# A change to a kernel

A Trainium2 kernel in raw Bass. Each change is traced through the code before it is run; then its result is given, and at the end why.

## The inputs

From the reference program:

~~~python
kernel_name = 'mk_xattn_ffn_d1_seqx_r8_f024b9'
~~~

The reference program's inputs, by name, type and shape:

~~~text
x: float32 [8, 256, 256]
ctx_512: float32 [8, 64, 64]
L0_xattn_Wq: float32 [256, 256]
L0_xattn_Wkv_expand: float32 [512, 64]
L0_xattn_Wout: float32 [256, 256]
L0_ffn_w1: float32 [1024, 256]
L0_ffn_g1: float32 [256]
L0_ffn_w2: float32 [1024, 256]
L0_ffn_g2: float32 [256]
L0_ffn_w3: float32 [256, 1024]
L0_ffn_g3: float32 [1024]
~~~

## The kernel

This version passes the check below. Parts that the changes do not touch are left out, as marked.

~~~python
import concourse.bass as bass
from concourse import mybir
from contextlib import ExitStack
fp32 = mybir.dt.float32
bf16 = mybir.dt.bfloat16
i16 = mybir.dt.int16
ALU = mybir.AluOpType
ACT = mybir.ActivationFunctionType
AX = mybir.AxisListType
P = 128
ROUND = 1.5 * 2.0 ** 23
INT_BIAS = 0x4080
MASKED = -1.0e36
CLIP = 1e-4
def need(engine, semaphore, value):
    if isinstance(value, int) and value <= 0:
        return
    engine.wait_ge(semaphore, value)
def build_program(nc, x_d, xT_d, ctxT_d, wqT_d, wkvT_d, woutT_d, w1T_d, g1_d, w2T_d, g2_d, w3T_d, g3_d, out_d):
    B, S, D = x_d.shape
    L, _, _, SK = ctxT_d.shape
    H = g3_d.shape[0]
    NH = 16
    HD = D // NH
    TB = S // P
    DC = D // P
    HC = H // P
    HPC = NH // DC
    PR = HPC // 2
    BD = TB * D
    NT = B * TB
    WN = H * D // P
    BLK = WN // P
    stack = ExitStack()
    with stack:
        def sb(name, shape, dt=fp32):
            return stack.enter_context(nc.sbuf_tensor(name, shape, dt))
        def bank(name, columns=512):
            return stack.enter_context(nc.psum_tensor(name, [P, columns], fp32))
        def sem(name):
            return stack.enter_context(nc.semaphore(name))
        x_sb = sb("x_sb", [P, NT * D])
        xT = sb("xT", [P, B, DC, S])
        w_in = sb("w_in", [P, 3 * WN])
        g12 = sb("g12", [P, 2, D])
        g3b = sb("g3b", [P, H])
        ident = sb("ident", [P, P])
# ... lines 48 to 65 left out
        neg_half = sb("neg_half", [P, NT])
# ... lines 67 to 83 left out
        w_ath = sb("w_ath", [P, 3])
        w_down = sb("w_down", [P, 1])
        wT = sb("wT", [P, 3 * WN], bf16)
        wide = bank("wide", 2048)
        bank4, bank5, bank6, bank7 = bank("bank4"), bank("bank5"), bank("bank6"), bank("bank7")
        halves = (bank6, bank7)
        down_banks, hT_banks = (bank4, bank7), (bank5, bank6)
# ... lines 91 to 104 left out
        pT_done, pT_ready, pv_done, rT_done, rT_ready, attnT_ready = map(sem, (
            "pT_done", "pT_ready", "pv_done", "rT_done", "rT_ready", "attnT_ready"))
# ... lines 107 to 109 left out
        ln_in, ln_out, ath_steps, ath_ready = map(sem, ("ln_in", "ln_out", "ath_steps", "ath_ready"))
        tanh_ready, tern_ready = sem("tanh_ready"), sem("tern_ready")
        AHEAD = 6
        def from_(b, first):
            return not isinstance(b, int) or b >= first
        def late(b):
            return isinstance(b, int) and AHEAD <= b < B
# ... lines 117 to 126 left out
        rms_eps = sb("rms_eps", [P, 1])
# ... lines 128 to 133 left out
        dq_x = sb("dq_x", [P, B * TB * 2])
        root_x = sb("root_x", [P, B * TB * 2])
        round_c = sb("round_c", [P, 2])
# ... lines 137 to 141 left out
        sum_sq = sb("sum_sq", [P, 2])
        c_h = sb("c_h", [P, 2, H])
        c_max = sb("c_max", [P, 2])
        r_h = sb("r_h", [P, 2])
        ms_h = sb("ms_h", [P, 2])
        bound_x = sb("bound_x", [P, B * TB * 2])
        bound_h = sb("bound_h", [P, 2])
        m_h = sb("m_h", [P, 2])
        rm_h = sb("rm_h", [P, 2])
        qs_h = sb("qs_h", [P, 2])
        dq_h = sb("dq_h", [P, 2])
        q_h = sb("q_h", [P, 2, H])
        hT = sb("hT", [P, 2, HC, P], bf16)
        y = sb("y", [P, 2, D])
        b_bn, b_stats, xc_ready, u_ready, b_ve, b_a, u_max_ready = map(sem, (
            "b_bn", "b_stats", "xc_ready", "u_ready", "b_ve", "b_a", "u_max_ready"))
        fbb_ready, mx_ready, rmx_ready, qsx_ready, dqx_ready, rootx_ready, boundx_ready = map(sem, (
            "fbb_ready", "mx_ready", "rmx_ready", "qsx_ready", "dqx_ready", "rootx_ready", "boundx_ready"))
        qx_ready, xT_done, xqT_ready = map(sem, ("qx_ready", "xT_done", "xqT_ready"))
        up1_done, up2_done, gate_ready, hh_ready, sq_ready, c_ready, cm_ready = map(sem, (
            "up1_done", "up2_done", "gate_ready", "hh_ready", "sq_ready", "c_ready", "cm_ready"))
        bound_ready, w_down_ready, ms_ready, r_ready, mh_ready, rmh_ready, qsh_ready, dqh_ready = map(sem, (
            "bound_ready", "w_down_ready", "ms_ready", "r_ready", "mh_ready", "rmh_ready", "qsh_ready", "dqh_ready"))
        qh_ready, hT_done, hT_ready, down_done, y_ready = map(sem, (
            "qh_ready", "hT_done", "hT_ready", "down_done", "y_ready"))
        stored = (sem("stored_even"), sem("stored_odd"))
        last_c_ready = sem("last_c_ready")
        def low_half(ap):
            return ap.bitcast(bf16).rearrange("p (n two) -> p n two", two=2)[:, :, 0]
        def schedule(engine, slot):
            for T in range(1, 3 * TB):
                slot(T, T % TB, T // TB)
            with engine.Fori(3, B - 2) as j:
                for t in range(TB):
                    slot(TB * j + t, t, j)
            for T in range(NT - 2 * TB, NT + 3):
                slot(T, T % TB, T // TB)
        def live_tile(T):
            return not isinstance(T, int) or 0 <= T < NT
        def last_tile(T):
            return isinstance(T, int) and T == NT - 1
        def tile_cols(b, t, n=D):
            return bass.ds(b * BD + t * D, n)
        with nc.Block() as block:
            @block.sync
            def _(sp):
                def load_x(b0, n):
                    return sp.dma_start(
                        x_sb[:, b0 * BD:(b0 + n) * BD].rearrange("p (n d) -> p n d", d=D),
                        x_d[b0:b0 + n].rearrange("b (t p) d -> p (b t) d", p=P))
                def load_xT(b0, n):
                    return sp.dma_start(xT[:, b0:b0 + n, :, :], xT_d[:, b0:b0 + n, :, :])
                load_xT(0, 1).then_inc(xT0_in, 16)
                sp.dma_start(ctxT[:], ctxT_d).then_inc(ctx_ld, 16)
                load_x(0, 1).then_inc(x0_in, 16)
                def load_w(i, w):
                    sp.dma_start(w_in[:, i * WN:(i + 1) * WN], w).then_inc(w_ld[i], 16)
                load_x(1, 2).then_inc(x12_in, 16)
                load_xT(1, 2).then_inc(xT12_in, 16)
                load_x(3, B - 3).then_inc(x_in, 16)
                for i, w in enumerate((w1T_d, w2T_d, w3T_d)):
                    load_w(i, w)
                sp.dma_start(woutT[:], woutT_d).then_inc(wout_ld, 16)
                load_xT(3, B - 3).then_inc(xT_in, 16)
                sp.dma_start(g12[:, 0, :], g1_d.partition_broadcast(P)).then_inc(g_ld, 16)
                sp.dma_start(g12[:, 1, :], g2_d.partition_broadcast(P)).then_inc(g_ld, 16)
                sp.dma_start(g3b[:], g3_d.partition_broadcast(P)).then_inc(g_ld, 16)
                def store(T, t):
                    need(sp, y_ready, T + 1)
                    sp.dma_start(out_d.rearrange("b s d -> (b s) d")[bass.ds(T * P, P), :],
                                 y[:, t, :]).then_inc(stored[t], 16)
                with sp.Fori(0, B) as j:
                    for t in range(TB):
                        store(TB * j + t, t)
                for t in range(TB):
                    sp.wait_ge(stored[t], 16 * B)
            @block.gpsimd
            def _(pool):
# ... lines 220 to 230 left out
                g.memset(round_c[:, 0:1], ROUND + INT_BIAS)
                g.memset(round_c[:, 1:2], -float(INT_BIAS))
                g.memset(ones[:], 1.0).then_inc(const_set, 1)
                pool.wait_ge(ones_set, 4)
                g.affine_select(out=ident[:], in_=ident[:], compare_op=ALU.is_equal, fill=0.0, base=0,
                                pattern=[[-1, P]], channel_multiplier=1).then_inc(ident_set, 1)
                g.affine_select(out=mask_h[:], in_=mask_h[:], compare_op=ALU.is_ge, fill=MASKED, base=0,
# ... lines 238 to 293 left out
                def log_branch():
# ... lines 295 to 299 left out
                    step(g.tensor_tensor(out=diff, in0=log, in1=diff, op=ALU.add))
                    g.tensor_scalar(w_ath[:], diff, 0.5 / 127, None, ALU.mult).then_inc(ath_ready, 1)
                    pool.wait_ge(ath_ready, 1)
                    g.tensor_scalar(w_down[:], w_ath[:, 2:3], CLIP / 127, None, ALU.mult).then_inc(w_down_ready, 1)
                def half_sums(b):
                    need(pool, sums_ready, b)
                    for t in range(TB):
                        need(pool, probs_ready, 2 * b + t + 1)
                        e = probs[:, t, :].rearrange("p (n h k) -> p n h k", h=2, k=SK // 2)
                        last = g.tensor_tensor(out=half_sum[:, t, :, :], in0=e[:, :, 0, :], in1=e[:, :, 1, :],
                                               op=ALU.add)
                    last.then_inc(half_ready, 1)
# ... lines 312 to 322 left out
                def token_scale(b):
                    need(pool, rmx_ready, b + 1)
                    need(pool, fbb_ready, b + 1)
                    need(pool, qx_ready, 2 * b)
                    for t in range(TB):
                        last = g.tensor_scalar(qs_x[:, t, :], rm_x[:, t, :], 127.0, fb_bound[:, t:t + 1], ALU.mult, ALU.min)
                    last.then_inc(qsx_ready, 1)
                def scaled(b):
                    need(pool, xc_ready, b + 1)
                    need(pool, qx_ready, 2 * b)
                    for t in range(TB):
                        last = g.tensor_tensor(out=u[:, t, :, :],
                                               in0=xc[:, t, :].unsqueeze(1).to_broadcast([P, 2, D]),
                                               in1=g12[:], op=ALU.mult)
                    last.then_inc(u_ready, 1)
                def iteration(j):
                    if from_(j, 3):
                        token_scale(j - 3)
                    if from_(j, 1):
                        values(j)
                    if from_(j, 2):
                        factor(j - 2)
                    if live(j + 2):
                        keys(j + 2)
                    if from_(j, 2):
                        scaled(j - 2)
                    if live(j + 1):
                        half_sums(j + 1)
                def gained(T, t):
                    need(pool, hh_ready, T + 1)
                    g.tensor_tensor(out=c_h[:, t, :], in0=hh[:, t, :], in1=g3b[:], op=ALU.mult).then_inc(c_ready, 1)
                def scales(T, t, b):
                    now, before = slice(t, t + 1), slice(1 - t, 2 - t)
                    if live_tile(T - 1):
                        need(pool, cm_ready, T)
                        need(pool, bound_ready, T)
                    if live_tile(T):
                        need(pool, sq_ready, T + 1)
                        g.tensor_tensor(out=ms_h[:, now], in0=sum_sq[:, now], in1=rms_eps[:],
                                        op=ALU.add).then_inc(ms_ready, 1)
                    if live_tile(T - 1):
                        g.tensor_scalar(m_h[:, before], c_max[:, before], bound_h[:, before], 127.0, ALU.mult,
                                        ALU.max).then_inc(mh_ready, 1)
                    if live_tile(T):
                        need(pool, ms_ready, T + 1)
                        g.tensor_tensor(out=r_h[:, now], in0=ms_h[:, now], in1=neg_half[:, 0:1],
                                        op=ALU.pow).then_inc(r_ready, 1)
                    if live_tile(T - 1):
                        need(pool, mh_ready, T)
                        need(pool, y_ready, T - 2)
                        g.tensor_tensor(out=dq_h[:, before], in0=m_h[:, before], in1=w_down[:],
                                        op=ALU.mult).then_inc(dqh_ready, 1)
                    if live_tile(T):
                        need(pool, r_ready, T + 1)
                        need(pool, boundx_ready, b + 1)
                        g.tensor_tensor(out=bound_h[:, now], in0=r_h[:, now], in1=bound_x[:, bass.ds(2 * T + 1, 1)],
                                        op=ALU.mult).then_inc(bound_ready, 1)
                def slot(T, t, b):
                    if live_tile(T) and not last_tile(T):
                        gained(T, t)
                    if t == 0 and late(b + AHEAD):
                        factor(b + AHEAD)
                        scaled(b + AHEAD)
                    scales(T, t, b)
                    if t == 1 and late(b + AHEAD):
                        token_scale(b + AHEAD)
                half_sums(0)
# ... lines 390 to 404 left out
                scaled(5)
                token_scale(5)
                slot(0, 0, 0)
                schedule(pool, slot)
            @block.tensor
            def _(pe):
                def transpose(out, in_, n=P):
                    return nc.tensor.matmul(out, in_, ident[0:n, 0:n], is_transpose=True, start=True, stop=True)
# ... lines 413 to 501 left out
                def transposed(bank_, q, n):
                    return nc.tensor.matmul(bank_[:].bitcast(bf16)[:, n * P:(n + 1) * P], low_half(q), ident_h[:],
                                            is_transpose=True, start=True, stop=True)
                def tokens_T(b, bank_):
                    need(pe, xqT_ready, b)
                    for t in range(TB):
                        need(pe, qx_ready, 2 * b + t + 1)
                        for w in range(2):
                            for c in range(DC):
                                last = transposed(bank_, q_x[:, t, w, c * P:(c + 1) * P], (t * 2 + w) * DC + c)
                    last.then_inc(xT_done, 1)
# ... lines 513 to 516 left out
                def iteration(j):
                    if live(j + 1):
                        scores(j + 1)
                    if j == 0:
                        pe.wait_ge(v_set, 2)
                    probs_T(j, 0)
                    if j == 0:
                        values_of(6, bank5)
                    if from_(j, 3):
                        need(pe, rT_ready, j)
                        tokens_T(j - 3, bank5)
                    if from_(j, 1):
                        project(j - 1)
                    probs_T(j, 1)
                    if j == 0:
                        pe.wait_ge(v_set, 4)
                    if j == 1:
                        weight_sum()
                        pe.wait_ge(ws_ready, 1)
                    if from_(j, 3):
                        need(pe, xqT_ready, j - 2)
                    if live(j + 2):
                        query(j + 2)
                    weigh(j)
                    recip_T(j)
# ... lines 542 to 548 left out
                def xqT_cols(T, n):
                    return xqT[:].rearrange("p t n k -> p (t n k)")[:, bass.ds((T * 2 * DC + n) * P, P)]
                def up(T, t, b, w):
                    if w == 0:
                        need(pe, xqT_ready, b + 1)
                        need(pe, gate_ready, T)
                    else:
                        need(pe, hh_ready, T)
                    w_cols = wT[:, w * WN:(w + 1) * WN].rearrange("p (c h) -> p c h", c=DC)
                    for n in range(H // 512):
                        for c in range(DC):
                            last = nc.tensor.matmul(wide[:, (w * 2 + n) * 512:(w * 2 + n + 1) * 512],
                                                    xqT_cols(T, w * DC + c), w_cols[:, c, n * 512:(n + 1) * 512],
                                                    start=(c == 0), stop=(c == DC - 1))
                    last.then_inc((up1_done, up2_done)[w], 1)
                def hidden_T(T, t):
                    need(pe, qh_ready, T + 1)
                    need(pe, hT_ready, T - 1)
                    for n in range(HC):
                        last = transposed(hT_banks[t], q_h[:, t, n * P:(n + 1) * P], n)
                    last.then_inc(hT_done, 1)
                def down(T, t):
                    need(pe, hT_ready, T + 1)
                    if isinstance(T, int) and T in (1, 3):
                        pe.wait_ge(xqT_ready, AHEAD + 1 + T // 2)
                    need(pe, y_ready, T - 1)
                    w_cols = wT[:, 2 * WN:3 * WN].rearrange("p (n d) -> p n d", d=D)
                    for n in range(HC):
                        last = nc.tensor.matmul(down_banks[t][:, 0:D], hT[:, t, n, :], w_cols[:, n, :],
                                                start=(n == 0), stop=(n == HC - 1))
                    last.then_inc(down_done, 1)
                def slot(T, t, b):
                    if live_tile(T + 1):
                        up(T + 1, 1 - t, b + t, 1)
                    if live_tile(T + 2):
                        up(T + 2, t, b + 1, 0)
                    if live_tile(T - 2):
                        down(T - 2, t)
                    if live_tile(T - 1):
                        hidden_T(T - 1, 1 - t)
                    if t == 0 and late(b + AHEAD - 1) and b > 0:
                        need(pe, y_ready, 2 * (b - 1))
                        tokens_T(b + AHEAD - 1, bank7)
                need(pe, shifted, 2 * B)
                up(0, 0, 0, 0)
                up(0, 0, 0, 1)
# ... lines 595 to 601 left out
                slot(0, 0, 0)
                project(7)
                tokens_T(5, bank7)
                need(pe, bank4_free, B)
                schedule(pe, slot)
            @block.scalar
            def _(act):
                a = nc.scalar
# ... lines 610 to 618 left out
                def recip_widen(b):
                    need(act, recip_ready, b + 1)
                    a.copy(recip_w[:].rearrange("p t (n d) -> p (t n) d", d=HD),
                           recip[:].rearrange("p t n -> p (t n)").unsqueeze(2).to_broadcast(
                               [P, TB * NH, HD])).then_inc(recip_wide, 1)
                def recip_T_copy(b):
                    need(act, rT_done, b + 1)
                    a.copy(recipT[:].rearrange("p c s -> p (c s)"), bank5[:]).then_inc(rT_ready, 1)
# ... lines 627 to 655 left out
                def quantise(b):
                    need(act, u_ready, b + 1)
                    need(act, qsx_ready, b + 1)
                    need(act, xT_done, b)
                    for t in range(TB):
                        for w in range(2):
                            last = a.activation(q_x[:, t, w, :], u[:, t, w, :], ACT.Identity,
                                                scale=qs_x[:, t, w:w + 1], bias=round_c[:, 0:1])
                        last.then_inc(qx_ready, 1)
                def tokens_T_copy(b, bank_):
                    need(act, xT_done, b + 1)
                    n = TB * 2 * DC * P
                    a.activation(xqT[:].rearrange("p t n k -> p (t n k)")[:, bass.ds(b * n, n)], bank_[:].bitcast(i16),
                                 ACT.Identity, bias=round_c[:, 1:2]).then_inc(xqT_ready, 1)
                def iteration(j):
                    if from_(j, 2):
                        recip_T_copy(j - 1)
                    if from_(j, 3):
                        quantise(j - 3)
                    recip_widen(j)
                    probs_T_copy(j, 0)
                    if from_(j, 3):
                        tokens_T_copy(j - 3, bank5)
                    if live(j + 1):
                        exponentials(j + 1, 0)
                    probs_T_copy(j, 1)
                    if live(j + 1):
                        exponentials(j + 1, 1)
                    if live(j + 2):
                        query_copy(j + 2)
# ... lines 686 to 714 left out
                def square(T, t, b):
                    need(act, hh_ready, T + 1)
                    need(act, rootx_ready, b + 1)
                    a.activation(sq_junk[:, t, :], hh[:, t, :], ACT.Square, scale=root_x[:, bass.ds(2 * T + 1, 1)],
                                 accum_out=sum_sq[:, t:t + 1]).then_inc(sq_ready, 1)
                def hidden_T_copy(T, t):
                    need(act, hT_done, T + 1)
                    a.activation(hT[:, t, :, :].rearrange("p n k -> p (n k)"), hT_banks[t][:].bitcast(i16), ACT.Identity,
                                 bias=round_c[:, 1:2]).then_inc(hT_ready, 1)
                def slot(T, t, b):
                    if live_tile(T + 1):
                        silu(T + 1, 1 - t, b + t)
                    if live_tile(T):
                        square(T, t, b)
                    if t == 0 and late(b + AHEAD - 1) and b > 0:
                        quantise(b + AHEAD - 1)
                    if t == 1 and late(b + AHEAD - 1) and b > 0:
                        tokens_T_copy(b + AHEAD - 1, bank7)
                    if live_tile(T - 2):
                        hidden_T_copy(T - 2, t)
                recip_T_copy(5)
                quantise(3)
                recip_widen(6)
# ... lines 738 to 751 left out
                square(0, 0, 0)
                quantise(5)
                tokens_T_copy(5, bank7)
                schedule(act, slot)
            @block.vector
            def _(dve):
                v = nc.vector
# ... lines 759 to 791 left out
                def residual(b):
                    need(dve, wo_done, b + 1)
                    cols = bass.ds(b * BD, BD)
                    v.tensor_tensor(x_sb[:, cols], bank4[:], x_sb[:, cols], ALU.add).then_inc(bank4_free, 1)
                def ternary(i):
                    need(dve, tanh_ready, i + 1)
                    v.tensor_scalar(wT[:, i * WN:(i + 1) * WN], w_in[:, i * WN:(i + 1) * WN], ROUND, ROUND, ALU.add,
                                    ALU.subtract).then_inc(tern_ready, 1)
                dve.wait_ge(ident_set, 1)
                v.tensor_copy(ident_h[:], ident[:]).then_inc(cast_set, 1)
                dve.wait_ge(const_set, 3)
                v.tensor_reduce(out=half_of[:], in_=head_of[:].rearrange("p (r h) -> p h r", h=2), op=ALU.add,
                                axis=AX.X).then_inc(half_of_set, 1)
                dve.wait_ge(wq_summed, 1)
# ... lines 806 to 820 left out
                def measure_sum(b):
                    for t in range(TB):
                        v.bn_stats(fb_bn[:, t, :], x_sb[:, tile_cols(b, t)]).then_inc(b_bn, 1)
                    need(dve, b_bn, 2 * b + 2)
                def aggregate_sum(b):
                    for t in range(TB):
                        last = v.bn_aggr(fb_mv[:, t, :], fb_bn[:, t, :])
                    last.then_inc(b_stats, 1)
# ... lines 829 to 834 left out
                def token_max(b):
                    need(dve, u_ready, b + 1)
                    v.tensor_reduce(out=u_max[:, bass.ds(b * 2 * TB, 2 * TB)].rearrange("p (t w) -> p t w", w=2), in_=u[:],
                                    op=ALU.max, axis=AX.X, apply_absolute_value=True).then_inc(u_max_ready, 1)
# ... lines 839 to 843 left out
                def dequant(b, n):
                    dve.wait_ge(u_max_ready, b + n)
                    dve.wait_ge(b_a, b + n)
                    tiles, cols = slice(b * TB, (b + n) * TB), slice(b * 2 * TB, (b + n) * 2 * TB)
                    v.tensor_tensor(m_x[:, tiles, :], u_max[:, cols].rearrange("p (t w) -> p t w", w=2),
                                    fb_a[:, tiles].unsqueeze(2).to_broadcast([P, n * TB, 2]), ALU.mult).then_inc(mx_ready, n)
                    dve.wait_ge(mx_ready, b + n)
                    v.scalar_tensor_tensor(out=dq_x[:, cols].rearrange("p (t w) -> p t w", w=2), in0=m_x[:, tiles, :],
                                           scalar=CLIP, in1=w_ath[:, 0:2].unsqueeze(1).to_broadcast([P, n * TB, 2]),
                                           op0=ALU.max, op1=ALU.mult).then_inc(dqx_ready, n)
                    dve.wait_ge(dqx_ready, b + n)
                    v.tensor_scalar(root_x[:, cols], dq_x[:, cols], float(H) ** -0.5, None,
                                    ALU.mult).then_inc(rootx_ready, n)
                    v.tensor_scalar(bound_x[:, cols], dq_x[:, cols], 127 / CLIP, None,
                                    ALU.mult).then_inc(boundx_ready, n)
                def iteration(j):
                    front = from_(j, 2)
                    sums(j)
                    if from_(j, 1):
                        divide(j - 1)
                    maximum(j + 1, 0)
                    maximum(j + 1, 1)
                    shift(j + 1, 0)
                    if from_(j, 1):
                        residual(j - 1)
                        need(dve, bank4_free, j)
                    shift(j + 1, 1)
                    if isinstance(j, int) and j == B - 2:
                        divide(j)
                    if from_(j, 1):
                        measure_sum(j - 1)
                    if front:
                        token_max(j - 2)
                    elif from_(j, 1):
                        need(dve, b_bn, 2)
                    if from_(j, 1):
                        aggregate_sum(j - 1)
                        centre(j - 1)
                    if front:
                        token_recip(j - 2)
# ... lines 884 to 909 left out
                iteration(4)
                ternary(2)
                iteration(5)
                dve.wait_ge(ath_ready, 1)
                dequant(0, 4)
                iteration(6)
                def gated(T, t):
                    need(dve, gate_ready, T + 1)
                    need(dve, up2_done, T + 1)
                    v.tensor_tensor(hh[:, t, :], gate[:, t, :], wide[:, H:2 * H], ALU.mult).then_inc(hh_ready, 1)
                def gained(T, t):
                    need(dve, hh_ready, T + 1)
                    v.tensor_tensor(c_h[:, t, :], hh[:, t, :], g3b[:], ALU.mult).then_inc(last_c_ready, 1)
                def quantise_hidden(T, t):
                    need(dve, qsh_ready, T + 1)
                    need(dve, hT_done, T - 1)
                    v.tensor_scalar(q_h[:, t, :], c_h[:, t, :], qs_h[:, t:t + 1], ROUND + INT_BIAS, ALU.mult,
                                    ALU.add).then_inc(qh_ready, 1)
                def hidden_max(T, t):
                    if last_tile(T):
                        dve.wait_ge(last_c_ready, 1)
                    else:
                        need(dve, c_ready, T + 1)
                    v.tensor_reduce(out=c_max[:, t:t + 1], in_=c_h[:, t, :], op=ALU.max, axis=AX.X,
                                    apply_absolute_value=True).then_inc(cm_ready, 1)
                def hidden_recip(T, t):
                    need(dve, cm_ready, T + 1)
                    v.reciprocal(rm_h[:, t:t + 1], c_max[:, t:t + 1]).then_inc(rmh_ready, 1)
                def hidden_scale(T, t):
                    one = slice(t, t + 1)
                    need(dve, rmh_ready, T + 1)
                    need(dve, bound_ready, T + 1)
                    v.tensor_scalar(qs_h[:, one], rm_h[:, one], 127.0, bound_h[:, one], ALU.mult, ALU.min).then_inc(qsh_ready, 1)
                def finish(T, t, b):
                    need(dve, down_done, T + 1)
                    need(dve, dqh_ready, T + 1)
                    need(dve, stored[t], 16 * b)
                    v.scalar_tensor_tensor(out=y[:, t, :], in0=down_banks[t][:, 0:D], scalar=dq_h[:, t:t + 1],
                                           in1=x_sb[:, bass.ds(T * D, D)], op0=ALU.mult,
                                           op1=ALU.add).then_inc(y_ready, 1)
                def slot(T, t, b):
                    front, measured = t == 1 and late(b + AHEAD), t == 0 and late(b + AHEAD) and T > 0
                    a = b + AHEAD
                    if live_tile(T) and not (isinstance(T, int) and T == 0):
                        gated(T, t)
                    if last_tile(T):
                        gained(T, t)
                    if live_tile(T - 1):
                        hidden_max(T - 1, 1 - t)
                    if front:
                        token_max(a)
                        token_recip(a)
                    if measured:
                        measure_sum(a)
                    if live_tile(T - 3):
                        finish(T - 3, 1 - t, b - 2 + t)
                    if measured:
                        aggregate_sum(a)
                    if measured:
                        centre(a)
                    if live_tile(T - 1):
                        hidden_recip(T - 1, 1 - t)
                    if live_tile(T - 1):
                        hidden_scale(T - 1, 1 - t)
                        quantise_hidden(T - 1, 1 - t)
                    if front:
                        dequant(a, 1)
                sums(7)
# ... lines 978 to 988 left out
                slot(0, 0, 0)
                residual(7)
                need(dve, bank4_free, 8)
                schedule(dve, slot)
def _layouts(x, ctx, wq, wkv, wout, w1, g1, w2, g2, w3, g3):
    import numpy as np
    def chunks(w):
        return w.T.reshape(w.shape[1] // P, P, w.shape[0]).transpose(1, 0, 2)
    def by_pair(w):
        return w.reshape(*w.shape[:-1], 4, 2, 32).swapaxes(-2, -3).reshape(w.shape)
    D = x.shape[2]
# ... lines 1000 to 1011 left out
_INS = ["x", "ctx_512", "L0_xattn_Wq", "L0_xattn_Wkv_expand", "L0_xattn_Wout", "L0_ffn_w1", "L0_ffn_g1",
        "L0_ffn_w2", "L0_ffn_g2", "L0_ffn_w3", "L0_ffn_g3"]
def kernel(**inputs):
# ... lines 1015 to 1019 left out
    for name, a in _layouts(*(np.asarray(inputs[name]) for name in _INS)).items():
        a = np.ascontiguousarray(a)
        arrays[f"in_{name}"] = a
        args.append(nc.dram_tensor(f"in_{name}", a.shape, mybir.dt.from_np(a.dtype), kind="ExternalInput").ap())
    out = nc.dram_tensor("out", inputs["x"].shape, fp32, kind="ExternalOutput").ap()
# ... lines 1025 to 1028 left out
~~~

## The check

Each version is built for the chip and then run in the instruction-level simulator with its race detector on. The run must end, and the outputs must be finite and agree with the reference within bounds. A version can fail by a data race, a semaphore race, a deadlock, NaN or inf, wrong values, a read of memory that it has not written, or a refusal by the build. The simulator fills memory that was never written with NaN and refuses most reads of bytes that still belong to an earlier tile. The race detector takes semaphore waits and drains, with what follows from them, as order. Queue order serves between TensorE's matmuls and transposes, except in the row-tile case below; on another engine it does not order a compute instruction's write after an earlier compute instruction's read, whatever the distance. It also counts as data races, when nothing orders them, two engines on one PSUM bank and 32-partition quadrant, reads included; two matmuls from different row tiles of one tiling mode into one bank and quadrant; and two Pool instructions in which different Q7 cores both read or both write the same 16 partitions, the cores being counted from each operand's start partition. A wait on an engine's compute instruction covers its earlier compute instructions. Most reads of SBUF or PSUM bytes last written under another tensor's name are refused, padding included.

## Change 1, to the kernel above

~~~diff
--- before.py
+++ after.py
@@ -3,6 +3,7 @@
 from contextlib import ExitStack
 fp32 = mybir.dt.float32
 bf16 = mybir.dt.bfloat16
+fp16 = mybir.dt.float16
 i16 = mybir.dt.int16
 ALU = mybir.AluOpType
 ACT = mybir.ActivationFunctionType
@@ -10,6 +11,7 @@
 P = 128
 ROUND = 1.5 * 2.0 ** 23
 INT_BIAS = 0x4080
+HALF_ROUND = 1536.0
 MASKED = -1.0e36
 CLIP = 1e-4
 def need(engine, semaphore, value):
@@ -144,14 +146,20 @@
         c_max = sb("c_max", [P, 2])
         r_h = sb("r_h", [P, 2])
         ms_h = sb("ms_h", [P, 2])
-        bound_x = sb("bound_x", [P, B * TB * 2])
-        bound_h = sb("bound_h", [P, 2])
-        m_h = sb("m_h", [P, 2])
+        bound_x = sb("bound_x", [P, NT, 2])
+        bound_h = sb("bound_h", [P, 2, 2])
+        w_least = sb("w_least", [P, 1])
         rm_h = sb("rm_h", [P, 2])
         qs_h = sb("qs_h", [P, 2])
         dq_h = sb("dq_h", [P, 2])
-        q_h = sb("q_h", [P, 2, H])
-        hT = sb("hT", [P, 2, HC, P], bf16)
+        q_h = sb("q_h", [P, 2, H], fp16)
+        hT = sb("hT", [P, 2, HC, P], fp16)
+        w3 = sb("w3", [P, WN], fp16)
+        w3_sum = sb("w3_sum", [1, D], fp16)
+        ones_h = sb("ones_h", [P, 1], fp16)
+        minus_h = sb("minus_h", [1, P], fp16)
+        ident_q = sb("ident_q", [P, P], fp16)
+        half_c = sb("half_c", [P, 1])
         y = sb("y", [P, 2, D])
         b_bn, b_stats, xc_ready, u_ready, b_ve, b_a, u_max_ready = map(sem, (
             "b_bn", "b_stats", "xc_ready", "u_ready", "b_ve", "b_a", "u_max_ready"))
@@ -160,26 +168,26 @@
         qx_ready, xT_done, xqT_ready = map(sem, ("qx_ready", "xT_done", "xqT_ready"))
         up1_done, up2_done, gate_ready, hh_ready, sq_ready, c_ready, cm_ready = map(sem, (
             "up1_done", "up2_done", "gate_ready", "hh_ready", "sq_ready", "c_ready", "cm_ready"))
-        bound_ready, w_down_ready, ms_ready, r_ready, mh_ready, rmh_ready, qsh_ready, dqh_ready = map(sem, (
-            "bound_ready", "w_down_ready", "ms_ready", "r_ready", "mh_ready", "rmh_ready", "qsh_ready", "dqh_ready"))
+        bound_ready, w_down_ready, ms_ready, r_ready, rmh_ready, qsh_ready, dqh_ready = map(sem, (
+            "bound_ready", "w_down_ready", "ms_ready", "r_ready", "rmh_ready", "qsh_ready", "dqh_ready"))
         qh_ready, hT_done, hT_ready, down_done, y_ready = map(sem, (
             "qh_ready", "hT_done", "hT_ready", "down_done", "y_ready"))
         stored = (sem("stored_even"), sem("stored_odd"))
         last_c_ready = sem("last_c_ready")
+        hT_in, w3_summed, w3_set, lastT_done, lastT_set = map(sem, (
+            "hT_in", "w3_summed", "w3_set", "lastT_done", "lastT_set"))
+        consts_h, ident_q_set, lastT_set2 = sem("consts_h"), sem("ident_q_set"), sem("lastT_set2")
         def low_half(ap):
             return ap.bitcast(bf16).rearrange("p (n two) -> p n two", two=2)[:, :, 0]
-        def schedule(engine, slot):
-            for T in range(1, 3 * TB):
-                slot(T, T % TB, T // TB)
-            with engine.Fori(3, B - 2) as j:
-                for t in range(TB):
-                    slot(TB * j + t, t, j)
-            for T in range(NT - 2 * TB, NT + 3):
+        def schedule(slot):
+            for T in range(1, NT + 4):
                 slot(T, T % TB, T // TB)
         def live_tile(T):
             return not isinstance(T, int) or 0 <= T < NT
+        def dequantised(b):
+            return max(b + 1, 4)
         def last_tile(T):
-            return isinstance(T, int) and T == NT - 1
+            return T == NT - 1
         def tile_cols(b, t, n=D):
             return bass.ds(b * BD + t * D, n)
         with nc.Block() as block:
@@ -210,9 +218,15 @@
                     need(sp, y_ready, T + 1)
                     sp.dma_start(out_d.rearrange("b s d -> (b s) d")[bass.ds(T * P, P), :],
                                  y[:, t, :]).then_inc(stored[t], 16)
-                with sp.Fori(0, B) as j:
-                    for t in range(TB):
-                        store(TB * j + t, t)
+                def transpose_hidden(T, t):
+                    need(sp, qh_ready, T + 1)
+                    need(sp, down_done, T - 1)
+                    sp.dma_start_transpose(hT[:, t, :, :], q_h[:, t, :]).then_inc(hT_in, 16)
+                for T in range(NT + 3):
+                    if T < NT - 1:
+                        transpose_hidden(T, T % TB)
+                    if T >= 3:
+                        store(T - 3, (T - 3) % TB)
                 for t in range(TB):
                     sp.wait_ge(stored[t], 16 * B)
             @block.gpsimd
@@ -231,6 +245,9 @@
                 g.memset(round_c[:, 0:1], ROUND + INT_BIAS)
                 g.memset(round_c[:, 1:2], -float(INT_BIAS))
                 g.memset(ones[:], 1.0).then_inc(const_set, 1)
+                g.memset(half_c[:], HALF_ROUND)
+                g.memset(ones_h[:], 1.0)
+                g.memset(minus_h[:], -HALF_ROUND).then_inc(consts_h, 1)
                 pool.wait_ge(ones_set, 4)
                 g.affine_select(out=ident[:], in_=ident[:], compare_op=ALU.is_equal, fill=0.0, base=0,
                                 pattern=[[-1, P]], channel_multiplier=1).then_inc(ident_set, 1)
@@ -301,6 +318,7 @@
                     g.tensor_scalar(w_ath[:], diff, 0.5 / 127, None, ALU.mult).then_inc(ath_ready, 1)
                     pool.wait_ge(ath_ready, 1)
                     g.tensor_scalar(w_down[:], w_ath[:, 2:3], CLIP / 127, None, ALU.mult).then_inc(w_down_ready, 1)
+                    g.tensor_scalar(w_least[:], w_ath[:, 2:3], CLIP, None, ALU.mult).then_inc(w_down_ready, 1)
                 def half_sums(b):
                     need(pool, sums_ready, b)
                     for t in range(TB):
@@ -350,40 +368,27 @@
                         half_sums(j + 1)
                 def gained(T, t):
                     need(pool, hh_ready, T + 1)
+                    need(pool, qh_ready, T - 1)
                     g.tensor_tensor(out=c_h[:, t, :], in0=hh[:, t, :], in1=g3b[:], op=ALU.mult).then_inc(c_ready, 1)
                 def scales(T, t, b):
-                    now, before = slice(t, t + 1), slice(1 - t, 2 - t)
-                    if live_tile(T - 1):
-                        need(pool, cm_ready, T)
-                        need(pool, bound_ready, T)
-                    if live_tile(T):
-                        need(pool, sq_ready, T + 1)
-                        g.tensor_tensor(out=ms_h[:, now], in0=sum_sq[:, now], in1=rms_eps[:],
-                                        op=ALU.add).then_inc(ms_ready, 1)
-                    if live_tile(T - 1):
-                        g.tensor_scalar(m_h[:, before], c_max[:, before], bound_h[:, before], 127.0, ALU.mult,
-                                        ALU.max).then_inc(mh_ready, 1)
-                    if live_tile(T):
-                        need(pool, ms_ready, T + 1)
-                        g.tensor_tensor(out=r_h[:, now], in0=ms_h[:, now], in1=neg_half[:, 0:1],
-                                        op=ALU.pow).then_inc(r_ready, 1)
-                    if live_tile(T - 1):
-                        need(pool, mh_ready, T)
-                        need(pool, y_ready, T - 2)
-                        g.tensor_tensor(out=dq_h[:, before], in0=m_h[:, before], in1=w_down[:],
-                                        op=ALU.mult).then_inc(dqh_ready, 1)
-                    if live_tile(T):
-                        need(pool, r_ready, T + 1)
-                        need(pool, boundx_ready, b + 1)
-                        g.tensor_tensor(out=bound_h[:, now], in0=r_h[:, now], in1=bound_x[:, bass.ds(2 * T + 1, 1)],
-                                        op=ALU.mult).then_inc(bound_ready, 1)
+                    now = slice(t, t + 1)
+                    need(pool, sq_ready, T + 1)
+                    g.tensor_tensor(out=ms_h[:, now], in0=sum_sq[:, now], in1=rms_eps[:], op=ALU.add).then_inc(ms_ready, 1)
+                    need(pool, ms_ready, T + 1)
+                    g.tensor_tensor(out=r_h[:, now], in0=ms_h[:, now], in1=neg_half[:, 0:1], op=ALU.pow).then_inc(r_ready, 1)
+                    need(pool, r_ready, T + 1)
+                    need(pool, boundx_ready, 2 * dequantised(b))
+                    need(pool, dqh_ready, T - 1)
+                    g.tensor_tensor(out=bound_h[:, t, :], in0=r_h[:, now].to_broadcast([P, 2]), in1=bound_x[:, T, :],
+                                    op=ALU.mult).then_inc(bound_ready, 1)
                 def slot(T, t, b):
                     if live_tile(T) and not last_tile(T):
                         gained(T, t)
                     if t == 0 and late(b + AHEAD):
                         factor(b + AHEAD)
                         scaled(b + AHEAD)
-                    scales(T, t, b)
+                    if live_tile(T):
+                        scales(T, t, b)
                     if t == 1 and late(b + AHEAD):
                         token_scale(b + AHEAD)
                 half_sums(0)
@@ -405,7 +410,7 @@
                 scaled(5)
                 token_scale(5)
                 slot(0, 0, 0)
-                schedule(pool, slot)
+                schedule(slot)
             @block.tensor
             def _(pe):
                 def transpose(out, in_, n=P):
@@ -561,34 +566,47 @@
                                                     xqT_cols(T, w * DC + c), w_cols[:, c, n * 512:(n + 1) * 512],
                                                     start=(c == 0), stop=(c == DC - 1))
                     last.then_inc((up1_done, up2_done)[w], 1)
-                def hidden_T(T, t):
+                def sum_w3():
+                    pe.wait_ge(consts_h, 1)
+                    need(pe, rT_ready, B)
+                    for n in range(HC):
+                        last = nc.tensor.matmul(bank5[0:1, 0:D], ones_h[:], w3[:, n * D:(n + 1) * D],
+                                                start=(n == 0), stop=(n == HC - 1))
+                    last.then_inc(w3_summed, 1)
+                def last_hidden_T(T, t):
                     need(pe, qh_ready, T + 1)
-                    need(pe, hT_ready, T - 1)
+                    pe.wait_ge(ident_q_set, 1)
                     for n in range(HC):
-                        last = transposed(hT_banks[t], q_h[:, t, n * P:(n + 1) * P], n)
-                    last.then_inc(hT_done, 1)
+                        last = nc.tensor.matmul(bank5[:].bitcast(fp16)[:, n * P:(n + 1) * P], q_h[:, t, n * P:(n + 1) * P],
+                                                ident_q[:], is_transpose=True, start=True, stop=True)
+                    last.then_inc(lastT_done, 1)
                 def down(T, t):
-                    need(pe, hT_ready, T + 1)
-                    if isinstance(T, int) and T in (1, 3):
-                        pe.wait_ge(xqT_ready, AHEAD + 1 + T // 2)
+                    if last_tile(T):
+                        pe.wait_ge(lastT_set, 1)
+                        pe.wait_ge(lastT_set2, 1)
+                    else:
+                        need(pe, hT_in, 16 * (T + 1))
+                    if T == 0:
+                        pe.wait_ge(w3_set, 1)
+                    if T == 1:
+                        pe.wait_ge(xqT_ready, AHEAD)
                     need(pe, y_ready, T - 1)
-                    w_cols = wT[:, 2 * WN:3 * WN].rearrange("p (n d) -> p n d", d=D)
                     for n in range(HC):
-                        last = nc.tensor.matmul(down_banks[t][:, 0:D], hT[:, t, n, :], w_cols[:, n, :],
-                                                start=(n == 0), stop=(n == HC - 1))
-                    last.then_inc(down_done, 1)
+                        nc.tensor.matmul(down_banks[t][:, 0:D], hT[:, t, n, :], w3[:, n * D:(n + 1) * D],
+                                         start=(n == 0), stop=False)
+                    nc.tensor.matmul(down_banks[t][:, 0:D], minus_h[:], w3_sum[:],
+                                     start=False, stop=True).then_inc(down_done, 1)
                 def slot(T, t, b):
                     if live_tile(T + 1):
                         up(T + 1, 1 - t, b + t, 1)
                     if live_tile(T + 2):
                         up(T + 2, t, b + 1, 0)
-                    if live_tile(T - 2):
-                        down(T - 2, t)
-                    if live_tile(T - 1):
-                        hidden_T(T - 1, 1 - t)
+                    if live_tile(T - 3):
+                        down(T - 3, 1 - t)
+                    if last_tile(T - 1):
+                        last_hidden_T(T - 1, 1 - t)
                     if t == 0 and late(b + AHEAD - 1) and b > 0:
-                        need(pe, y_ready, 2 * (b - 1))
-                        tokens_T(b + AHEAD - 1, bank7)
+                        tokens_T(b + AHEAD - 1, hT_banks[b % 2])
                 need(pe, shifted, 2 * B)
                 up(0, 0, 0, 0)
                 up(0, 0, 0, 1)
@@ -602,8 +620,9 @@
                 slot(0, 0, 0)
                 project(7)
                 tokens_T(5, bank7)
+                sum_w3()
                 need(pe, bank4_free, B)
-                schedule(pe, slot)
+                schedule(slot)
             @block.scalar
             def _(act):
                 a = nc.scalar
@@ -717,21 +736,28 @@
                     need(act, rootx_ready, b + 1)
                     a.activation(sq_junk[:, t, :], hh[:, t, :], ACT.Square, scale=root_x[:, bass.ds(2 * T + 1, 1)],
                                  accum_out=sum_sq[:, t:t + 1]).then_inc(sq_ready, 1)
-                def hidden_T_copy(T, t):
-                    need(act, hT_done, T + 1)
-                    a.activation(hT[:, t, :, :].rearrange("p n k -> p (n k)"), hT_banks[t][:].bitcast(i16), ACT.Identity,
-                                 bias=round_c[:, 1:2]).then_inc(hT_ready, 1)
+                def quantise_hidden(T, t):
+                    need(act, qsh_ready, T + 1)
+                    need(act, hT_in, 16 * (T - 1))
+                    a.activation(q_h[:, t, :], c_h[:, t, :], ACT.Identity, scale=qs_h[:, t:t + 1],
+                                 bias=half_c[:]).then_inc(qh_ready, 1)
+                def last_T_copy(t):
+                    act.wait_ge(lastT_done, 1)
+                    a.copy(hT[:, t, 0:HC // 2, :].rearrange("p n k -> p (n k)"),
+                           bank5[:].bitcast(fp16)[:, 0:H // 2]).then_inc(lastT_set, 1)
                 def slot(T, t, b):
                     if live_tile(T + 1):
                         silu(T + 1, 1 - t, b + t)
                     if live_tile(T):
                         square(T, t, b)
+                    if live_tile(T - 1):
+                        quantise_hidden(T - 1, 1 - t)
+                    if last_tile(T - 1):
+                        last_T_copy(1 - t)
                     if t == 0 and late(b + AHEAD - 1) and b > 0:
                         quantise(b + AHEAD - 1)
                     if t == 1 and late(b + AHEAD - 1) and b > 0:
-                        tokens_T_copy(b + AHEAD - 1, bank7)
-                    if live_tile(T - 2):
-                        hidden_T_copy(T - 2, t)
+                        tokens_T_copy(b + AHEAD - 1, hT_banks[b % 2])
                 recip_T_copy(5)
                 quantise(3)
                 recip_widen(6)
@@ -752,7 +778,9 @@
                 square(0, 0, 0)
                 quantise(5)
                 tokens_T_copy(5, bank7)
-                schedule(act, slot)
+                act.wait_ge(w3_summed, 1)
+                a.copy(w3_sum[:], bank5[0:1, 0:D]).then_inc(w3_set, 1)
+                schedule(slot)
             @block.vector
             def _(dve):
                 v = nc.vector
@@ -795,10 +823,11 @@
                     v.tensor_tensor(x_sb[:, cols], bank4[:], x_sb[:, cols], ALU.add).then_inc(bank4_free, 1)
                 def ternary(i):
                     need(dve, tanh_ready, i + 1)
-                    v.tensor_scalar(wT[:, i * WN:(i + 1) * WN], w_in[:, i * WN:(i + 1) * WN], ROUND, ROUND, ALU.add,
-                                    ALU.subtract).then_inc(tern_ready, 1)
+                    v.tensor_scalar(w3[:] if i == 2 else wT[:, i * WN:(i + 1) * WN], w_in[:, i * WN:(i + 1) * WN],
+                                    ROUND, ROUND, ALU.add, ALU.subtract).then_inc(tern_ready, 1)
                 dve.wait_ge(ident_set, 1)
                 v.tensor_copy(ident_h[:], ident[:]).then_inc(cast_set, 1)
+                v.tensor_copy(ident_q[:], ident[:]).then_inc(ident_q_set, 1)
                 dve.wait_ge(const_set, 3)
                 v.tensor_reduce(out=half_of[:], in_=head_of[:].rearrange("p (r h) -> p h r", h=2), op=ALU.add,
                                 axis=AX.X).then_inc(half_of_set, 1)
@@ -854,7 +883,10 @@
                     dve.wait_ge(dqx_ready, b + n)
                     v.tensor_scalar(root_x[:, cols], dq_x[:, cols], float(H) ** -0.5, None,
                                     ALU.mult).then_inc(rootx_ready, n)
-                    v.tensor_scalar(bound_x[:, cols], dq_x[:, cols], 127 / CLIP, None,
+                    v.tensor_scalar(bound_x[:, tiles, 0], dq_x[:, cols].rearrange("p (t w) -> p t w", w=2)[:, :, 1],
+                                    127 / CLIP, None, ALU.mult).then_inc(boundx_ready, n)
+                    dve.wait_ge(boundx_ready, 2 * b + n)
+                    v.tensor_scalar(bound_x[:, tiles, 1], bound_x[:, tiles, 0], w_down[:], None,
                                     ALU.mult).then_inc(boundx_ready, n)
                 def iteration(j):
                     front = from_(j, 2)
@@ -910,7 +942,7 @@
                 iteration(4)
                 ternary(2)
                 iteration(5)
-                dve.wait_ge(ath_ready, 1)
+                dve.wait_ge(w_down_ready, 2)
                 dequant(0, 4)
                 iteration(6)
                 def gated(T, t):
@@ -920,11 +952,10 @@
                 def gained(T, t):
                     need(dve, hh_ready, T + 1)
                     v.tensor_tensor(c_h[:, t, :], hh[:, t, :], g3b[:], ALU.mult).then_inc(last_c_ready, 1)
-                def quantise_hidden(T, t):
-                    need(dve, qsh_ready, T + 1)
-                    need(dve, hT_done, T - 1)
-                    v.tensor_scalar(q_h[:, t, :], c_h[:, t, :], qs_h[:, t:t + 1], ROUND + INT_BIAS, ALU.mult,
-                                    ALU.add).then_inc(qh_ready, 1)
+                def last_T_copy(t):
+                    dve.wait_ge(lastT_done, 1)
+                    v.tensor_copy(hT[:, t, HC // 2:HC, :].rearrange("p n k -> p (n k)"),
+                                  bank5[:].bitcast(fp16)[:, H // 2:H]).then_inc(lastT_set2, 1)
                 def hidden_max(T, t):
                     if last_tile(T):
                         dve.wait_ge(last_c_ready, 1)
@@ -939,7 +970,13 @@
                     one = slice(t, t + 1)
                     need(dve, rmh_ready, T + 1)
                     need(dve, bound_ready, T + 1)
-                    v.tensor_scalar(qs_h[:, one], rm_h[:, one], 127.0, bound_h[:, one], ALU.mult, ALU.min).then_inc(qsh_ready, 1)
+                    need(dve, qh_ready, T - 1)
+                    v.tensor_scalar(qs_h[:, one], rm_h[:, one], 127.0, bound_h[:, t, 0:1], ALU.mult, ALU.min).then_inc(qsh_ready, 1)
+                def hidden_worth(T, t):
+                    one = slice(t, t + 1)
+                    need(dve, y_ready, T - 1)
+                    v.tensor_scalar(dq_h[:, one], c_max[:, one], bound_h[:, t, 1:2], w_least[:], ALU.mult,
+                                    ALU.max).then_inc(dqh_ready, 1)
                 def finish(T, t, b):
                     need(dve, down_done, T + 1)
                     need(dve, dqh_ready, T + 1)
@@ -950,28 +987,29 @@
                 def slot(T, t, b):
                     front, measured = t == 1 and late(b + AHEAD), t == 0 and late(b + AHEAD) and T > 0
                     a = b + AHEAD
-                    if live_tile(T) and not (isinstance(T, int) and T == 0):
+                    if live_tile(T) and T > 0:
                         gated(T, t)
                     if last_tile(T):
                         gained(T, t)
                     if live_tile(T - 1):
                         hidden_max(T - 1, 1 - t)
+                        hidden_recip(T - 1, 1 - t)
+                    if live_tile(T - 1):
+                        hidden_scale(T - 1, 1 - t)
+                        hidden_worth(T - 1, 1 - t)
                     if front:
                         token_max(a)
                         token_recip(a)
                     if measured:
                         measure_sum(a)
-                    if live_tile(T - 3):
-                        finish(T - 3, 1 - t, b - 2 + t)
+                    if last_tile(T - 1):
+                        last_T_copy(1 - t)
+                    if live_tile(T - 4):
+                        finish(T - 4, t, b - 2)
                     if measured:
                         aggregate_sum(a)
                     if measured:
                         centre(a)
-                    if live_tile(T - 1):
-                        hidden_recip(T - 1, 1 - t)
-                    if live_tile(T - 1):
-                        hidden_scale(T - 1, 1 - t)
-                        quantise_hidden(T - 1, 1 - t)
                     if front:
                         dequant(a, 1)
                 sums(7)
@@ -989,7 +1027,7 @@
                 slot(0, 0, 0)
                 residual(7)
                 need(dve, bank4_free, 8)
-                schedule(dve, slot)
+                schedule(slot)
 def _layouts(x, ctx, wq, wkv, wout, w1, g1, w2, g2, w3, g3):
     import numpy as np
     def chunks(w):
~~~

### Trace

1. The diff, hunk by hunk.
- Names: `fp16` and `HALF_ROUND` = 1536 are added.
- Buffers: `bound_x` becomes [P, NT, 2] and `bound_h` becomes [P, 2, 2]. `m_h` goes. `q_h` and `hT` become fp16. `w3`, `w3_sum`, `ones_h`, `minus_h`, `ident_q`, `half_c` and `w_least` are new.
- Semaphores: `mh_ready` goes. `hT_in`, `w3_summed`, `w3_set`, `lastT_done`, `lastT_set`, `lastT_set2`, `consts_h` and `ident_q_set` are added.
- `schedule`: the loop is unrolled, T = 1 to NT+3.
- SP: a DMA transpose of `q_h` into `hT` for T < NT-1, interleaved with the stores.
- Pool: new memsets and `w_least`. `gained` also waits on `qh_ready`, and `scales` is cut to ms, r and bound.
- PE: `sum_w3` and `last_hidden_T` use bank5. `down` reads `w3` and adds a K=1 correction, and moves to T-3. `tokens_T` uses `hT_banks[b % 2]`.
- ACT: `quantise_hidden` moves here, with `last_T_copy` and the copy into `w3_sum`.
- DVE: `ternary(2)` writes `w3`, a cast writes `ident_q`, `dequant` makes two bound columns, `hidden_worth` is new, and `finish` moves from T-3 to T-4.

2. Sizes. `bank4[:]` (512 columns) is added to TB·D columns, and `wide[:, H:2 * H]` has 2048 columns behind it. With TB = 2 this gives D = 256 and H = 1024, so HC = 8 and DC = 2. `residual(7)` with `bank4_free` 8 gives B = 8 and NT = 16.

3. Arithmetic. `quantise_hidden` yields 1536 + q with |q| ≤ 127, so 1409 to 1663, where fp16 steps by 1. The conversion therefore rounds to an integer. The sum of ternary weights over 1024 rows is at most 1024 in size, exact in fp16. The products sum below 1024·1663 ≈ 1.7M < 2^24, exact in fp32. The last matmul, `minus_h` against `w3_sum`, subtracts 1536 times that sum. The values agree.

4. First writers. `half_c`, `ones_h` and `minus_h` come from Pool before `consts_h`, and `sum_w3` waits on it. ACT meets `half_c` through `qsh_ready`, whose DVE producer waited on Pool's `bound_ready`. `w3` is written by `ternary(2)` before `iteration(5)`, and PE's `need(pe, shifted, 2 * B)` lies after the later shifts on DVE. `w3_sum` is covered by `w3_set` at T == 0. These close.

5. `boundx_ready`. `dequant(0, 4)` adds 4, waits `2 * b + n` = 4, then adds 4, for 8. `dequant(6, 1)` starts from 12, waits 13 and ends at 14. Pool waits `2 * dequantised(b)`: 8 for b = 0 to 3, 14 for b = 6. The counts fit if batches 4 and 5 were handled singly; that call is in lines left out.

6. Banks. `tokens_T(6)` is at b = 1 in bank6 and `tokens_T(7)` at b = 2 in bank5. The latter waits `xqT_ready` 7, whose ACT producer follows the `w3_sum` copy, so bank5's read is finished. `down(1)` writes bank7 after `xqT_ready` 6, that is after batch 5's copy. This closes on those waits.

7. The DMA transpose. `q_h` is 2-byte, the issuer is SP, the destination is SBUF and there are 128 partitions. The Trainium skill's DMA page asks for HWDGE, a 2-byte dtype, an SBUF destination and a partition multiple of 16. All are met, and only SP transposes in the printed lines. `need(sp, down_done, T - 1)` guards reuse of `hT`, and ACT's `hT_in` wait 16·(T-1) guards `q_h`.

8. Does the new wait in `hidden_worth` ever come true? The lines: `need(dve, y_ready, T - 1)` before writing `dq_h[:, one]`. `y_ready` is incremented only by `finish`, which is also on DVE. In slot(T) the order is `hidden_worth(T - 1, 1 - t)` first, then `finish(T - 4, t, b - 2)`.
- slot(1): `hidden_worth(0)` waits y_ready ≥ -1; `need` returns at once.
- slot(2): `hidden_worth(1)` waits ≥ 0; it returns at once.
- slot(3): `hidden_worth(2, 0)` waits ≥ 1. `finish(T - 4)` has had arguments -3, -2, and here -1: none live. `finish(0)` is issued in slot(4), behind this wait on the same queue.

So at T = 3 DVE waits for an instruction it has not reached.

9. Could any other place supply that increment? SP and PE only wait on `y_ready`; the one printed `.then_inc(y_ready, 1)` is in `finish`. `schedule` starts at T = 1 and slot(0) calls `finish(-4)`, which is not live. In the old code the wait of the same value for `dq_h` stood on Pool, while DVE ran `finish(T - 3)`; DVE could then go on and satisfy it. Here both the move to DVE and the extra slot of delay put the increment behind the wait: slot T needs finishes through T-3, while only those through T-5 have been issued. Every later trip has the same gap (slot 10 needs 8, with 6 issued).

10. What the other engines do then. `finish(0)` never runs, so `store(0)` on SP, which needs `y_ready` 1, never runs. DVE's `gated(4)` is not reached, so PE's `hh_ready` waits and ACT's squares stop. No engine can release DVE.

11. A second place: DVE's `gained(15)` writes `c_h[:, 1, :]`, which ACT's `quantise_hidden(13)` reads. ACT issues `silu(15)` before `quantise_hidden(13)` in slot(14), so DVE's `gate_ready` 16 does not cover that read, and `gained` on DVE has no `qh_ready` wait of 14. PE's `up2_done` 16 also brings nothing later than `hT_in` for tile 10. This would be an unordered write after a read, but it lies at T = 15, after the stop.

12. Earlier races before the stop. Pool's `gained(2)` waits `qh_ready` 1, DVE's `hidden_scale(2)` waits `qh_ready` 1, and Pool's `bound_h` for tile 2 waits `dqh_ready` 1. Tiles 0 to 2 are guarded in the printed lines.

13. Weighing. The self-wait on `y_ready` in DVE slot(3) is certain on every schedule and comes long before the race at tile 15. The forecast is a deadlock: DVE stops at `hidden_worth(2)`, waiting for `finish(0)` queued behind it.

Verdict before the run: it deadlocks (chance of passing: 2 in 100).

### Result

The version failed with a semaphore race.

~~~text
SemaphoreRace: PE (I-1375) waits for semaphore $200 hT_in >= 16, which can be met by SP (I-67) (incremented it to 16) and also by SP (I-69) (incremented it to 32): on hardware the wait may pass after either.
~~~

## Trying a fix

PE's wait for `hT_in` >= 16 is `down(0)`'s. SP's I-67 and I-69 are `transpose_hidden(0)` and `transpose_hidden(1)`, taking the one count to 16 and 32. For both, `need(sp, down_done, T - 1)` returns at once, so both DMAs can be in flight. A DMA's 16 increments come from several engines, so part of each can make 16 with tile 0 unfinished. The shared `hT_in` of the change is the fault. A repair needs one count per slot: transpose T then follows `down(T - 2)`, which already waited. ACT's wait has the same slip. Hidden behind it are the self-wait of step 8, cured by four `dq_h` slots; the `c_h` race of step 11; and both `last_T_copy` reads in bank5, cured by moving DVE's half to bank6.

~~~diff
--- before.py
+++ after.py
@@ -152,5 +152,5 @@
         rm_h = sb("rm_h", [P, 2])
         qs_h = sb("qs_h", [P, 2])
-        dq_h = sb("dq_h", [P, 2])
+        dq_h = sb("dq_h", [P, 4])
         q_h = sb("q_h", [P, 2, H], fp16)
         hT = sb("hT", [P, 2, HC, P], fp16)
@@ -175,6 +175,7 @@
         stored = (sem("stored_even"), sem("stored_odd"))
         last_c_ready = sem("last_c_ready")
-        hT_in, w3_summed, w3_set, lastT_done, lastT_set = map(sem, (
-            "hT_in", "w3_summed", "w3_set", "lastT_done", "lastT_set"))
+        hT_in = (sem("hT_in_even"), sem("hT_in_odd"))
+        w3_summed, w3_set, lastT_done, lastT_set = map(sem, (
+            "w3_summed", "w3_set", "lastT_done", "lastT_set"))
         consts_h, ident_q_set, lastT_set2 = sem("consts_h"), sem("ident_q_set"), sem("lastT_set2")
         def low_half(ap):
@@ -222,5 +223,5 @@
                     need(sp, qh_ready, T + 1)
                     need(sp, down_done, T - 1)
-                    sp.dma_start_transpose(hT[:, t, :, :], q_h[:, t, :]).then_inc(hT_in, 16)
+                    sp.dma_start_transpose(hT[:, t, :, :], q_h[:, t, :]).then_inc(hT_in[t], 16)
                 for T in range(NT + 3):
                     if T < NT - 1:
@@ -578,5 +579,6 @@
                     pe.wait_ge(ident_q_set, 1)
                     for n in range(HC):
-                        last = nc.tensor.matmul(bank5[:].bitcast(fp16)[:, n * P:(n + 1) * P], q_h[:, t, n * P:(n + 1) * P],
+                        last = nc.tensor.matmul(hT_banks[2 * n // HC][:].bitcast(fp16)[:, n * P:(n + 1) * P],
+                                                q_h[:, t, n * P:(n + 1) * P],
                                                 ident_q[:], is_transpose=True, start=True, stop=True)
                     last.then_inc(lastT_done, 1)
@@ -586,5 +588,5 @@
                         pe.wait_ge(lastT_set2, 1)
                     else:
-                        need(pe, hT_in, 16 * (T + 1))
+                        need(pe, hT_in[t], 16 * (T // 2 + 1))
                     if T == 0:
                         pe.wait_ge(w3_set, 1)
@@ -739,5 +741,5 @@
                 def quantise_hidden(T, t):
                     need(act, qsh_ready, T + 1)
-                    need(act, hT_in, 16 * (T - 1))
+                    need(act, hT_in[t], 16 * (T // 2))
                     a.activation(q_h[:, t, :], c_h[:, t, :], ACT.Identity, scale=qs_h[:, t:t + 1],
                                  bias=half_c[:]).then_inc(qh_ready, 1)
@@ -952,9 +954,10 @@
                 def gained(T, t):
                     need(dve, hh_ready, T + 1)
+                    need(dve, qh_ready, T - 1)
                     v.tensor_tensor(c_h[:, t, :], hh[:, t, :], g3b[:], ALU.mult).then_inc(last_c_ready, 1)
                 def last_T_copy(t):
                     dve.wait_ge(lastT_done, 1)
                     v.tensor_copy(hT[:, t, HC // 2:HC, :].rearrange("p n k -> p (n k)"),
-                                  bank5[:].bitcast(fp16)[:, H // 2:H]).then_inc(lastT_set2, 1)
+                                  bank6[:].bitcast(fp16)[:, H // 2:H]).then_inc(lastT_set2, 1)
                 def hidden_max(T, t):
                     if last_tile(T):
@@ -975,6 +978,6 @@
                 def hidden_worth(T, t):
                     one = slice(t, t + 1)
-                    need(dve, y_ready, T - 1)
-                    v.tensor_scalar(dq_h[:, one], c_max[:, one], bound_h[:, t, 1:2], w_least[:], ALU.mult,
+                    need(dve, y_ready, T - 3)
+                    v.tensor_scalar(dq_h[:, T % 4:T % 4 + 1], c_max[:, one], bound_h[:, t, 1:2], w_least[:], ALU.mult,
                                     ALU.max).then_inc(dqh_ready, 1)
                 def finish(T, t, b):
@@ -982,5 +985,5 @@
                     need(dve, dqh_ready, T + 1)
                     need(dve, stored[t], 16 * b)
-                    v.scalar_tensor_tensor(out=y[:, t, :], in0=down_banks[t][:, 0:D], scalar=dq_h[:, t:t + 1],
+                    v.scalar_tensor_tensor(out=y[:, t, :], in0=down_banks[t][:, 0:D], scalar=dq_h[:, T % 4:T % 4 + 1],
                                            in1=x_sb[:, bass.ds(T * D, D)], op0=ALU.mult,
                                            op1=ALU.add).then_inc(y_ready, 1)
~~~

Each `hT_in` count now rises only after its previous waiters have passed. `hidden_worth(T)` waits for `finish(T - 4)`, issued one slot earlier, so DVE no longer waits on itself. The wait in `gained(15)` is met from ACT's slot 14, and bank6 is free after batch 6's copy. One more semaphore and two more `dq_h` columns should fit. The main risk is an unseen ordering in left-out lines or another fault that the first message hid. Chance of passing: 77 in 100.

The patched version passed the check.

The run confirms the `hT_in` split together with the other hunks; it was not run on a chip. No run tested the `dq_h`, `c_h` or bank6 hunks alone. The split cures the fault: two transposes may still be in flight, each on its own count, so it asks no wait for another parity. The split is not the only repair, as the try's "A repair needs one count per slot" would have it: a wait on SP for tile T - 1's full count before transpose T would remove this race too, but would keep the two transposes from being in flight together. The patch keeps the change; the split costs one semaphore and the `dq_h` hunk two columns. The printed lines show no further place to mend.

## Why change 1 failed

The Trainium skill's DMA page states the rule: a DMA's 16 increments come from engines that finish independently, so each in-flight slot needs its own semaphore. On a chip, tile 1's early increments could complete tile 0's count while part of `hT` is stale (not run). Before the change no DMA filled `hT`: PE raised `hT_done` and ACT raised `hT_ready`, each one engine in order.

The trace in hindsight. Step 7 went wrong. `need(sp, down_done, T - 1)` does guard the reuse of `hT`, but ACT's `hT_in` wait of 16·(T-1) does not guard `q_h`, since increments of transpose T - 1 can fill it while transpose T - 2 still reads. The step never asked which DMAs can raise the count that PE and ACT wait on. Step 12 passes over the same gap: its waits guard `c_h`, `qs_h` and `bound_h`, not the count for tiles 0 and 1, so its claim that tiles 0 to 2 are guarded is false.

The self-wait of steps 8 and 9 does follow from the code, but no run showed it. The ranking in step 13 fails: PE issues `down(0)` in slot(3), and its `up(4, …, 1)` needs only `gated(3)`, which stands before `hidden_worth(2)`. Between the two, `up(5, …, 0)` waits for ACT's `silu(4)`, whose own waits are in left-out lines; the message shows that the race at `down(0)`'s wait was reported first. Step 10 left that out. The patched version waits `y_ready` T - 3 with `T % 4` columns, which the finishes already issued meet.

The race of step 11 is closed there: DVE's `gained` has `need(dve, qh_ready, T - 1)`. No step visited the two `last_T_copy` reads, by ACT and DVE, of bank5 after the same `lastT_done`, a bank conflict that no run showed; the patched version splits them over bank5 and bank6.

To carry over. When a DMA is moved into a pipeline, put the first two trips into its waits: if the second can be issued both before the consumer has passed its wait for the first and before the first's full count has come, give each slot its own semaphore, or order the second DMA after one of the two. Before ranking a deadlock first, check which waits the other engines still reach.
